# A change to a kernel

A Trainium2 kernel in raw Bass. Each change is traced through the code before it is run; then its result is given, and at the end why.

## The inputs

From the reference program:

~~~python
kernel_name = 'mk_flamingo_gated_d2_seqx_r4_04c359'
~~~

The reference program's inputs, by name, type and shape:

~~~text
x: float32 [16, 100, 256]
ctx_1024: float32 [16, 361, 256]
mask_Bx1x1xS2_ff0: float32 [16, 1, 1, 361]
g_xattn: float32 [2]
g_ffn: float32 [2]
L0_xattn_Wq: float32 [256, 1024]
L0_xattn_bq: float32 [1024]
L0_xattn_Wk: float32 [256, 1024]
L0_xattn_bk: float32 [1024]
L0_xattn_Wv: float32 [256, 1024]
L0_xattn_bv: float32 [1024]
L0_xattn_Wo: float32 [1024, 256]
L0_xattn_bo: float32 [256]
L0_xattn_ln_gamma: float32 [256]
L0_xattn_ln_beta: float32 [256]
L0_ffn_router_w: float32 [8, 256]
L0_ffn_router_b: float32 [8]
L0_ffn_lang_w: float32 [4, 256]
L0_ffn_lang_b: float32 [4]
L0_ffn_w1: float32 [8, 256, 1024]
L0_ffn_b1: float32 [8, 1024]
L0_ffn_w2: float32 [8, 1024, 256]
L0_ffn_b2: float32 [8, 256]
L1_xattn_Wq: float32 [256, 256]
L1_xattn_bq: float32 [256]
L1_xattn_Wk: float32 [256, 256]
L1_xattn_bk: float32 [256]
L1_xattn_Wv: float32 [256, 256]
L1_xattn_bv: float32 [256]
L1_xattn_Wo: float32 [256, 256]
L1_xattn_bo: float32 [256]
L1_ffn_gate_w: float32 [8, 256]
L1_ffn_up_w: float32 [8, 256, 256]
L1_ffn_up_b: float32 [8, 256]
L1_ffn_down_w: float32 [8, 256, 256]
L1_ffn_down_b: float32 [8, 256]
L1_ffn_sh_up_w: float32 [256, 256]
L1_ffn_sh_up_b: float32 [256]
L1_ffn_sh_down_w: float32 [256, 256]
L1_ffn_sh_down_b: float32 [256]
~~~

## The kernel

This version passes the check below. Parts that the changes do not touch are left out, as marked.

~~~python
from contextlib import ExitStack
import concourse.bass as bass
from concourse import mybir
F32 = mybir.dt.float32
F32R = mybir.dt.float32r
U32 = mybir.dt.uint32
ALU = mybir.AluOpType
ACT = mybir.ActivationFunctionType
AX = mybir.AxisListType
P = 128
B, S, D = 16, 100, 256
NTOK = B * S
SC = 361
H = 16
DC = D // P
# ... lines 16 to 22 left out
E = 8
# ... lines 24 to 29 left out
NR = E + 4
# ... lines 31 to 48 left out
    for sem, value in waits:
        eng.wait_ge(sem, value)
def three_pass(pe, out, left, right, first, last):
    pe.matmul(out, left[0], right[0], start=first, stop=False)
    pe.matmul(out, left[0], right[1], start=False, stop=False)
    return pe.matmul(out, left[1], right[0], start=False, stop=last)
class Core:
    pass
def allocate_persistent(nc, ctx, t):
    def sb(name, shape, dt=F32):
        return ctx.enter_context(nc.sbuf_tensor(name, shape, dt))
    t.x = sb("x_rows", [S, B, D])
    t.xT = [sb(f"xnormT_{k}", [P, DC, NTOK], F32R) for k in ("hi", "lo")]
    t.ident = sb("identity", [P, P])
    t.bias = sb("bias_cols", [P, NBIAS])
    t.bq0s = sb("bq0_scaled", [P, CH0])
    t.bq1s = sb("bq1_scaled", [P, DC])
    t.gate_rows = sb("g_rows", [S, 4])
    t.tanh_g = sb("tanh_g", [S, 4])
    t.minus_half = sb("minus_half", [S, B])
# ... lines 69 to 74 stand in the diff
        def sem(name):
            return ctx.enter_context(nc.semaphore(name))
        x_in = [sem(f"pre_x_loaded{k}") for k in range(2)]
        g_in, bias_in = sem("pre_g_loaded"), sem("pre_bias_loaded")
        pool_own, dve_own, act_own = sem("pre_pool_own"), sem("pre_dve_own"), sem("pre_act_own")
        rstd_ready, xn_ready = sem("pre_rstd_ready"), sem("pre_xn_ready")
        turned, high_ready, low_ready = sem("pre_turned"), sem("pre_high"), sem("pre_low")
        stats_ready, ident_ready = sem("pre_stats_ready"), sem("pre_ident_ready")
        weights_low, q_low = sem("pre_weights_low"), sem("pre_q_low")
        stats = ctx.enter_context(nc.sbuf_tensor("pre_stats", [S, B, 6], F32))
# ... lines 85 to 90 stand in the diff
        @block.sync
        def _(sp):
            for k in range(2):
                half = slice(k * HALF, (k + 1) * HALF)
                sp.dma_start(t.x[:, half, :], dram["x"][half].rearrange("b s d -> s b d")).then_inc(x_in[k], 16)
            sp.dma_start(t.gate_rows[:, 0:2], dram["g_xattn"].rearrange("(a g) -> a g", a=1)
                         .to_broadcast([S, 2])).then_inc(g_in, 16)
            sp.dma_start(t.gate_rows[:, 2:4], dram["g_ffn"].rearrange("(a g) -> a g", a=1)
# ... lines 99 to 104 stand in the diff
            pool.memset(t.ident[:], 0.0).then_inc(pool_own, 1)
            pool.memset(t.minus_half[:], -0.5).then_inc(pool_own, 1)
            pool.wait_ge(pool_own, 2)
            pool.affine_select(out=t.ident[:], in_=t.ident[:], compare_op=ALU.not_equal, fill=1.0,
                               base=0, pattern=[[-1, P]], channel_multiplier=1).then_inc(ident_ready, 1)
            for k in range(2):
                half = slice(k * HALF, (k + 1) * HALF)
                pool.wait_ge(stats_ready, k + 1)
                pool.tensor_scalar(var_eps[:, half], t.mv0[:, half, 1], LN_EPS, None, ALU.add)\
                    .then_inc(pool_own, 1)
                pool.wait_ge(pool_own, k + 3)
                pool.tensor_tensor(t.rstd0[:, half], var_eps[:, half], t.minus_half[:, half], ALU.pow)\
                    .then_inc(rstd_ready, 1)
            inputs.split_context_low(pool)
            for k in "kvo":
                inputs.split_low(pool, k, weights_low)
        @block.scalar
        def _(act):
            act.wait_ge(g_in, 32)
# ... lines 124 to 127 left out
            act.mul(t.bq0s[:], t.bias[:, q0:q0 + n0], DK0 ** -0.5).then_inc(act_own, 1)
            act.mul(t.bq1s[:], t.bias[:, q1:q1 + n1], -(DK1 ** -0.5)).then_inc(act_own, 1)
# ... lines 130 to 140 left out
        def _(dve):
            for k in range(2):
                dve.wait_ge(x_in[k], 16)
                for b in range(k * HALF, (k + 1) * HALF):
                    dve.bn_stats(stats[:, b, :], t.x[:, b, :]).then_inc(dve_own, 1)
                for b in range(k * HALF, (k + 1) * HALF):
                    dve.wait_ge(dve_own, b + 1)
                    ins = dve.bn_aggr(t.mv0[:, b, :], stats[:, b, :])
                ins.then_inc(stats_ready, 1)
            for b in range(B + 2):
                if b % HALF == 0 and b < B:
                    dve.wait_ge(rstd_ready, b // HALF + 1)
                    dve.wait_ge(stats_ready, b // HALF + 1)
                if b < B:
                    if b >= 4:
                        dve.wait_ge(turned, b - 3)
                    dve.tensor_scalar(xn[b % 4][:], t.x[:, b, :], t.mv0[:, b, 0:1], t.rstd0[:, b:b + 1],
                                      ALU.subtract, ALU.mult).then_inc(xn_ready, 1)
                if b >= 2:
                    c = b - 2
                    dve.wait_ge(high_ready, c + 1)
                    cols = slice(c * S, (c + 1) * S)
# ... lines 163 to 168 stand in the diff
            for b in range(B):
                pe.wait_ge(xn_ready, b + 1)
                if b >= 4:
                    pe.wait_ge(low_ready, b - 3)
                for c in range(DC):
                    ins = pe.transpose(ps[b % 4][:, c, :], xn[b % 4][:, c * P:(c + 1) * P], t.ident[0:S, 0:S])
                ins.then_inc(turned, 1)
LAG_T, LAG_V = 2, 3
RING = 3
PAIRS = B // 2
class Job:
    def __init__(self, part, kind, batch, args, step):
        self.part, self.kind, self.batch, self.args, self.step = part, kind, batch, args, step
def side_jobs0(batch, h, odd):
    nxt, prev = batch + 1, batch - 1
    jobs = []
    if h == 0:
        jobs.append(("K", batch, (CH0 - 1,)))
        if not odd:
# ... lines 188 to 246 left out
        pair = 1 if part == "middle" else PAIR_OF[part]
# ... lines 248 to 250 left out
    def of(self, part, where=None):
# ... lines 252 to 259 left out
    def before(self, job, far=RING):
# ... lines 261 to 269 left out
class AttentionInputs:
    def __init__(self, nc, ctx, t, dram, layer):
        L0 = layer == 0
        n = f"a{layer}_"
        nch = CH0 if L0 else DC
        width = nch * P
        def sb(name, shape, dt=F32):
            return ctx.enter_context(nc.sbuf_tensor(n + name, shape, dt))
        def parts(name, shape):
            return [sb(f"{name}_{k}", shape, F32R) for k in ("hi", "lo")]
        def sem(name):
            return ctx.enter_context(nc.semaphore(n + name))
        self.nc, self.t, self.dram, self.n = nc, t, dram, n
        self.L0, self.nch, self.width, self.pre = L0, nch, width, f"L{layer}_xattn_"
# ... lines 284 to 290 left out
        self.w_in = {k: sem(f"w{k}_loaded") for k in "kqvo"}
# ... lines 292 to 295 left out
    def stage(self, ctx):
        self.raw = {k: ctx.enter_context(self.nc.sbuf_tensor(f"{self.n}raw_w{k}", list(w[0].shape), F32))
                    for k, w in self.parts.items()}
    def load(self, sp):
        sp.dma_start(self.ctx_raw[:], self.dram["ctxT"][0].rearrange("(c p) s -> p c s", p=P))\
            .then_inc(self.ctx_in, 16)
        for k, raw in self.raw.items():
            sp.dma_start(raw[:], self.dram[self.pre + "W" + k].rearrange("(c p) n -> p c n", p=P))\
                .then_inc(self.w_in[k], 16)
        sp.dma_start(self.bv_rows[:], self.dram[self.pre + "bv"].to_broadcast([S, self.width]))\
            .then_inc(self.rows_in, 16)
        sp.dma_start(self.bo_rows[:], self.dram[self.pre + "bo"].to_broadcast([S, D])).then_inc(self.rows_in, 16)
        if self.L0:
            sp.dma_start(self.gamma[:], self.dram["L0_xattn_ln_gamma"].to_broadcast([S, D]))\
                .then_inc(self.rows_in, 16)
            sp.dma_start(self.beta[:], self.dram["L0_xattn_ln_beta"].to_broadcast([S, D]))\
                .then_inc(self.rows_in, 16)
# ... lines 313 to 315 left out
    def split_context_low(self, pool):
# ... lines 317 to 320 left out
        pool.tensor_tensor(self.cT[0][1][:, :, 0:SC], self.ctx_raw[:], self.cT[0][0][:, :, 0:SC].bitcast(F32),
                           ALU.subtract).then_inc(self.ctx_low, 1)
    def split_high(self, act, k):
        act.wait_ge(self.w_in[k], 16)
        act.mul(self.parts[k][0][:], self.raw[k][:], self.scale[k]).then_inc(self.w_high, 1)
    def split_low(self, eng, k, done):
        eng.wait_ge(self.w_high, "kqvo".index(k) + 1)
        if self.scale[k] == 1.0:
            ins = eng.tensor_tensor(self.parts[k][1][:], self.raw[k][:], self.parts[k][0][:].bitcast(F32),
                                    ALU.subtract)
        else:
            ins = eng.scalar_tensor_tensor(out=self.parts[k][1][:], in0=self.raw[k][:], scalar=self.scale[k],
                                           in1=self.parts[k][0][:].bitcast(F32),
                                           op0=ALU.mult, op1=ALU.subtract)
        ins.then_inc(done, 1)
def attention(nc, t, dram, layer, inputs):
    L0 = layer == 0
# ... lines 338 to 344 left out
    n = f"a{layer}_"
# ... lines 346 to 353 left out
    with ExitStack() as ctx:
        def sb(name, shape, dt=F32):
            return ctx.enter_context(nc.sbuf_tensor(n + name, shape, dt))
        def ps(name):
            return ctx.enter_context(nc.psum_tensor(n + name, [P, 512], F32))
        def parts(name, shape):
            return [sb(f"{name}_{k}", shape, F32R) for k in ("hi", "lo")]
        def sem(name):
            return ctx.enter_context(nc.semaphore(n + name))
# ... lines 363 to 404 left out
        chain, pool_chain = sem("dve_chain"), sem("pool_chain")
# ... lines 406 to 443 left out
        block = ctx.enter_context(nc.Block())
        @block.sync
        def _(sp):
# ... lines 447 to 452 left out
            def load_mask(b, k):
                wait(sp, mask_ready, b - 1)
                src = dram["mask"][b:b + 1, :] if isinstance(b, int) else dram["mask"][bass.ds(b, 1), :]
                sp.dma_start(mask_rows[k][:], src.to_broadcast([S, SC])).then_inc(mask_in[k], 16)
# ... lines 457 to 570 left out
        def _(pool):
# ... lines 572 to 590 left out
            def split_low(b, k):
                pool.wait_ge(ctx_high, b + 1)
                pool.tensor_tensor(cT[k][1][:, :, 0:SC], ctx_raw[:], cT[k][0][:, :, 0:SC].bitcast(F32),
                                   ALU.subtract).then_inc(ctx_low, 1)
# ... lines 595 to 604 left out
            def mask_queries(pair, local):
                for c in range(nch):
                    pool.wait_ge(q_parts, nch * pair + c + 1)
                    wait(pool, scores, G(pair, local, 0) - H)
                    for k in range(2):
                        src = q_part[k][:, c, local * S:(local + 1) * S].bitcast(F32)
                        ins = pool.tensor_tensor(
                            qm[local][k][:, c * hpc:(c + 1) * hpc, :],
                            src[:, None, :].to_broadcast([P, hpc, S]),
                            head_mask[:, :, None].to_broadcast([P, hpc, S]), ALU.mult)
# ... lines 615 to 659 left out
        def _(act):
            biases = {"K": t.bias[:, slice(*span(f"bk{layer}"))], "Q": t.bq0s if L0 else t.bq1s}
# ... lines 662 to 666 left out
            def probabilities(name, pair, local, h):
# ... lines 668 to 670 left out
                if L0:
                    act.activation(probs[h % 4][:, 0:SC], s_ps[h % 2][0:S, 0:SC], ACT.Exp,
                                   bias=minus_max[:, h % 4:h % 4 + 1],
                                   accum_out=row_sum[:, local, h:h + 1]).then_inc(exped, 1)
                else:
                    act.activation(probs[h % 4][:, 0:SC], logits[h % 2][:], ACT.Exp,
                                   bias=minus_max[:, h % 4:h % 4 + 1], scale=-1.0).then_inc(exped, 1)
# ... lines 678 to 683 left out
            def read(name, pair, j):
# ... lines 685 to 689 left out
                if j.kind == "K":
                    (c,) = j.args
                    ins = act.activation(kT[0 if L0 else j.batch % 2][0][:, c, :], bank[:, 0:CM], ACT.Identity,
                                         bias=biases["K"][:, c:c + 1])
                elif j.kind == "Q":
# ... lines 695 to 700 left out
                    ins = act.activation(to, bank[:, 0:m], ACT.Identity, bias=biases["Q"][:, c:c + 1])
# ... lines 702 to 730 left out
        def _(dve):
            biases = {"K": t.bias[:, slice(*span(f"bk{layer}"))], "Q": t.bq0s if L0 else t.bq1s}
            CH = 2 if L0 else 1
            def link(ins, b, k):
                ins.then_inc(chain, 1)
                wait_apart(dve, (chain, CH * b + k + 1))
# ... lines 737 to 755 left out
            def scale_o(pair, local, half):
# ... lines 757 to 764 left out
                dve.tensor_tensor(to, o[:, :, 0:dv], row_inv[:, 0:m, None].to_broadcast([S, m, dv]),
                                  ALU.mult).then_inc(o_scaled, 1)
            def read(name, pair, j):
                b = 2 * pair + j.batch
                bank = r_ps[j.n % RING]
                if j.kind == "Q" and not L0:
# ... lines 771 to 776 left out
                    dve.tensor_tensor(q_part[1][:, c, :], q_flat[:, c, :], q_part[0][:, c, :].bitcast(F32),
                                      ALU.subtract).then_inc(q_parts, 1)
# ... lines 779 to 785 left out
                if j.kind == "K":
                    (c,) = j.args
                    k = kT[0 if L0 else j.batch % 2]
                    ins = dve.scalar_tensor_tensor(out=k[1][:, c, :], in0=bank[:, 0:CM],
                                                   scalar=biases["K"][:, c:c + 1], in1=k[0][:, c, :].bitcast(F32),
                                                   op0=ALU.add, op1=ALU.subtract)
                elif j.kind == "Q":
# ... lines 793 to 795 left out
                    ins = dve.scalar_tensor_tensor(out=qT[1][:, c, at:at + m], in0=bank[:, 0:m],
                                                   scalar=biases["Q"][:, c:c + 1],
                                                   in1=qT[0][:, c, at:at + m].bitcast(F32),
                                                   op0=ALU.add, op1=ALU.subtract)
                elif j.kind == "OT":
                    c0, m = (4 * j.args[0], 4) if L0 else (0, DC)
                    ins = dve.tensor_tensor(oT[1][:, c0:c0 + m, :],
                                            bank[:, 0:m * S].rearrange("p (c s) -> p c s", s=S),
                                            oT[0][:, c0:c0 + m, :].bitcast(F32), ALU.subtract)
# ... lines 805 to 814 left out
                elif j.kind == "XT":
                    ins = dve.tensor_tensor(t.xT[1][:, :, xcols(b)],
                                            bank[:, 0:DC * S].rearrange("p (c s) -> p c s", s=S),
                                            t.xT[0][:, :, xcols(b)].bitcast(F32), ALU.subtract)
                ins.then_inc(job_dve, 1)
            def mean_var(k, rows, b, at, out):
                link(dve.bn_stats(stats[:, k, :], rows), b, at)
                dve.bn_aggr(mv[:, k, :], stats[:, k, :]).then_inc(out, 1)
            def part(name, pair):
# ... lines 824 to 827 left out
                for local, h in steps(name):
# ... lines 829 to 838 left out
                    if p is not None:
                        if L0 and h == 5:
# ... lines 841 to 843 left out
                            dve.tensor_scalar(xn_bo[:], brow(p), m, r, ALU.subtract, ALU.mult)\
# ... lines 845 to 847 left out
                        if L0 and h == 11:
                            dve.wait_ge(y_rstd, p + 1)
                            dve.tensor_scalar(z[:], y[:], mv[:, 0, 0:1], rstd[:, 0:1], ALU.subtract, ALU.mult)\
                               .then_inc(z_ready, 1)
                        if h == (12 if L0 else 11):
                            wait_apart(dve, (x_ready, p + 1))
                            mean_var(1, brow(p), p, 1 if L0 else 0, x_stats)
                        if h == 13:
                            dve.wait_ge(x_rstd, p + 1)
                            dve.tensor_scalar(t.xn[:], brow(p), mv[:, 1, 0:1], rstd[:, 1:2],
                                              ALU.subtract, ALU.mult).then_inc(xn_ready, 1)
                    for j in plan.of(name, (local, h)):
                        read(name, pair, j)
            walk(dve, part)
class Router:
    LAST = 8
    def __init__(self, nc, ctx, t, dram, layer, banks):
        def sb(name, shape, dt=F32):
            return ctx.enter_context(nc.sbuf_tensor(n + name, shape, dt))
        def sem(name):
            return ctx.enter_context(nc.semaphore(n + name))
# ... lines 869 to 877 stand in the diff
        self.lang = sb("lang", [S, B, 4])
        self.mix = sb("mix", [S, B, 4])
        self.one = sb("one_per_token", [S, B])
        self.inv = sb("inverse", [S, B])
# ... lines 882 to 909 stand in the diff
            for d in range(DC):
                ins = three_pass(pe, self.banks[c % 2][0:self.nr, 0:TC], [x[:, d, :] for x in self.w],
                                 [x[:, d, c * TC:(c + 1) * TC] for x in self.t.xT], d == 0, d == DC - 1)
            ins.then_inc(self.logits_done, 1)
    def turn_logits(self, pe):
        pe.wait_ge(self.logits_read, NTC)
        for b in range(B):
            ins = pe.transpose(self.banks[0][0:S, b * self.nr:(b + 1) * self.nr],
                               self.logitT[:, b * S:(b + 1) * S], self.t.ident[0:self.nr, 0:self.nr])
        ins.then_inc(self.logit_turned, 1)
    def turn_gates(self, pe, chunks):
        pe.wait_ge(self.gates_ready, 1)
        for c in chunks:
            if c >= 2:
                pe.wait_ge(self.gatesT_ready, c - 1)
            for j in range(BPC):
                ins = pe.transpose(self.banks[c % 2][0:E, j * S:(j + 1) * S], self.gates[:, BPC * c + j, :],
                                   self.t.ident[0:S, 0:S])
            ins.then_inc(self.gates_turned, 1)
    def exponents(self, act, k):
# ... lines 930 to 944 stand in the diff
            dve.tensor_copy(self.logitT[:, c * TC:(c + 1) * TC], self.banks[c % 2][0:self.nr, 0:TC])\
                .then_inc(self.logits_read, 1)
    def copy_gates(self, dve, chunks):
        for c in chunks:
            dve.wait_ge(self.gates_turned, c + 1)
            dve.tensor_copy(self.t.gatesT[:, c * TC:(c + 1) * TC], self.banks[c % 2][0:E, 0:TC])\
                .then_inc(self.gatesT_ready, 1)
    def link(self, dve, ins):
        ins.then_inc(self.chain, 1)
        self.links += 1
        dve.wait_ge(self.chain, self.links)
    def softmax_start(self, dve, to, x, m):
        self.link(dve, dve.tensor_reduce(self.one[:], x, AX.X, ALU.max))
        dve.tensor_tensor(to, x, self.per_token(self.one, m), ALU.subtract).then_inc(self.ask_exp, 1)
    def softmax_end(self, dve, x, m, k):
        dve.wait_ge(self.exp_done, k + 1)
        self.link(dve, dve.tensor_reduce(self.one[:], x, AX.X, ALU.add))
        self.link(dve, dve.reciprocal(self.inv[:], self.one[:]))
        self.link(dve, dve.tensor_tensor(x, x, self.per_token(self.inv, m), ALU.mult))
    @staticmethod
    def per_token(x, m):
        return x[:, :, None].to_broadcast([S, B, m])
    def stage(self, dve, k):
        L0, logit, mix, lang, prob, top = self.layer == 0, self.logit, self.mix, self.lang, self.prob, self.top
        turned = self.banks[0][0:S, 0:B * self.nr].rearrange("s (b e) -> s b e", e=self.nr)
        if k == 0:
            dve.wait_ge(self.logit_turned, 1)
            if L0:
                self.link(dve, dve.tensor_tensor(
                    logit[:], turned, self.bias[:, None, :].to_broadcast([S, B, self.nr]), ALU.add))
                self.softmax_start(dve, lang[:], logit[:, :, E:NR], 4)
            else:
                self.link(dve, dve.tensor_copy(logit[:], turned))
        if L0 and k == 1:
            self.softmax_end(dve, lang[:], 4, 0)
            self.link(dve, dve.tensor_tensor(mix[:, :, 0:3], lang[:, :, 0:3], lang[:, :, 1:4], ALU.add))
            self.link(dve, dve.tensor_copy(mix[:, :, 3:4], lang[:, :, 3:4]))
        if k == 2:
            if L0:
# ... lines 984 to 986 left out
                self.link(dve, ins)
# ... lines 988 to 990 left out
        if k == 4:
            for b in range(B):
                ins = dve.max(top[:, b, :], prob[:, b, :])
            self.link(dve, ins)
        if k == 5:
            for b in range(B):
                ins = dve.max_index(self.index[:, b, :], top[:, b, :], prob[:, b, :])
            self.link(dve, ins)
        if k == 6:
            dve.tensor_copy(self.index_f[:], self.index[:, :, 0:2])
            self.link(dve, dve.tensor_tensor(self.one[:], top[:, :, 0], top[:, :, 1], ALU.add))
            if not L0:
                self.link(dve, dve.tensor_scalar(self.one[:], self.one[:], 1e-20, None, ALU.add))
            self.link(dve, dve.reciprocal(self.inv[:], self.one[:]))
        if k == 7:
            dve.tensor_tensor(top[:, :, 0:2], top[:, :, 0:2], self.per_token(self.inv, 2), ALU.mult)
            for i in range(2):
                ins = dve.tensor_tensor(self.hit[i][:], self.iota[:, None, :].to_broadcast([S, B, E]),
                                        self.per_token(self.index_f[:, :, i], E), ALU.is_equal)
            self.link(dve, ins)
        if k == 8:
            for i in range(2):
                ins = dve.tensor_tensor(self.hit[i][:], self.hit[i][:], self.per_token(top[:, :, i], E), ALU.mult)
            self.link(dve, ins)
            dve.tensor_tensor(self.gates[:], self.hit[0][:], self.hit[1][:], ALU.add).then_inc(self.gates_ready, 1)
LAG_Y = 2
def experts0(nc, t, dram, closing):
    STEPS = NTC * HC0
    n = "e0_"
    with ExitStack() as ctx:
        def sb(name, shape, dt=F32):
            return ctx.enter_context(nc.sbuf_tensor(n + name, shape, dt))
        def ps(name):
            return ctx.enter_context(nc.psum_tensor(n + name, [P, 512], F32))
        def sem(name):
            return ctx.enter_context(nc.semaphore(n + name))
        w1 = [[sb(f"w1_{k}{p}", [P, DC, HID0], F32R) for p in ("hi", "lo")] for k in range(2)]
        w2 = [[sb(f"w2_{k}{p}", [P, HC0, D], F32R) for p in ("hi", "lo")] for k in range(2)]
        raw = [sb(f"w_raw{k}", [P, 1024]) for k in range(4)]
        b2 = sb("b2_rows", [E, D])
        gate = [sb(f"gate{k}", [P, NTOK]) for k in range(2)]
        h = [sb(f"hidden{k}", [P, TC]) for k in range(4)]
        h_parts = [[sb(f"hidden{k}{p}", [P, TC], F32R) for p in ("hi", "lo")] for k in range(4)]
# ... lines 1034 to 1038 left out
        w_high, w_low, b2_in = sem("w_high"), sem("w_low"), sem("b2_loaded")
# ... lines 1040 to 1043 left out
        router = Router(nc, ctx, t, dram, 0, spare)
        block = ctx.enter_context(nc.Block())
# ... lines 1046 to 1062 left out
            part("tail", E // 2)
        def steps(name):
            return [(e, c, k) for e in range(2) for c in range(NTC) for k in range(HC0)]
        def step_no(pair, e, c, k):
            return 2 * STEPS * pair + STEPS * e + HC0 * c + k
        @block.sync
        def _(sp):
            def load(e, k):
                wait(sp, w_low, 4 * e + k - 3)
                e_ = slice(e, e + 1) if isinstance(e, int) else bass.ds(e, 1)
                if k < 2:
                    sp.dma_start(raw[k][:], dram["L0_ffn_w1"][e_, k * P:(k + 1) * P, :]
                                 .rearrange("a p n -> (a p) n")).then_inc(raw_in[k], 16)
                else:
                    rows = slice((k - 2) * 4 * P, (k - 1) * 4 * P)
                    sp.dma_start(raw[k][:].rearrange("p (c d) -> p c d", d=D),
                                 dram["L0_ffn_w2"][e_, rows, :].rearrange("a (c p) d -> p (a c) d", p=P))\
                        .then_inc(raw_in[k], 16)
            def load_gate(e, slot):
# ... lines 1082 to 1088 stand in the diff
            for k in range(4):
                load(1, k)
            router.store_gates(sp)
            load_gate(0, 0)
            load_gate(1, 1)
            with sp.Fori(1, E // 2) as i:
                for e in range(2):
                    load_gate(2 * i + e, e)
                    for k in range(4):
                        load(2 * i + e, k)
        def w_piece(slot, k):
            return [x[:, k, :] for x in w1[slot]] if k < 2 else [x[:, (k - 2) * 4:(k - 1) * 4, :] for x in w2[slot]]
        def raw_piece(k):
            return raw[k][:] if k < 2 else raw[k][:].rearrange("p (c d) -> p c d", d=D)
        @block.gpsimd
        def _(pool):
            def low(e, slot, k):
                pool.wait_ge(w_high, 4 * e + k + 1)
                to = w_piece(slot, k)
                pool.tensor_tensor(to[1], raw_piece(k), to[0].bitcast(F32), ALU.subtract).then_inc(w_low, 1)
# ... lines 1109 to 1137 left out
        def _(act):
# ... lines 1139 to 1144 left out
            def part(name, pair):
                for e, c, k in steps(name):
                    if (b := closed_at(name, STEPS * e + HC0 * c + k, 4)) is not None:
                        closing.high(act, b)
                    if name == "tail":
                        continue
                    s = step_no(pair, e, c, k)
                    wait_apart(act, (hidden, s + 1), (split, s - 3))
                    at = (2 * pair + e) * HC0 + k
                    b = t.bias[:, at:at + 1] if isinstance(at, int) else t.bias[:, bass.ds(at, 1)]
                    act.activation(h[k % 4][:], h_ps[k % 2][:, 0:TC], ACT.Gelu, bias=b).then_inc(activated, 1)
                    if k == 5 and not (name == "last" and e == 1):
                        high_of(2 * pair + e + 1, 1 - e, c)
                    if name == "first" and s in EXP_AT:
                        router.exponents(act, EXP_AT[s])
                    if name == "first" and s - 1 in INIT_AT:
                        c = INIT_AT[s - 1]
                        act.wait_ge(init_done, c + 1)
                        for d in range(DC):
                            ins = act.copy(t.accT[:, d, c * TC:(c + 1) * TC], spare[d][:, 0:TC])
                            ins.then_inc(init_read, 1)
# ... lines 1166 to 1172 stand in the diff
                    closing.low(dve, b)
                if (b := closed_at(name, s, 2)) is not None:
                    closing.norm(dve, b)
                if (b := closed_at(name, s, 1)) is not None:
                    closing.add_to_x(dve, b)
            def read_y(pair, e, c):
                m = NTC * (2 * pair + e) + c
                dve.wait_ge(y_done, HC0 * (m + 1))
                dve.wait_ge(gate_in[e % 2], 16 * (pair + 1 + e // 2))
                wait(dve, summed, m)
                for d in range(DC):
                    ins = dve.tensor_tensor(gated[d][:], y_ps[c % 2][d][:, 0:TC],
                                            gate[e % 2][:, c * TC:(c + 1) * TC], ALU.mult)
                ins.then_inc(y_read, 1)
            def part(name, pair):
                for e, c, k in steps(name):
                    if name == "tail":
                        close(name, STEPS * e + HC0 * c + k)
                        if (e, c, k) == (0, 0, 1):
# ... lines 1192 to 1194 left out
                    if name == "first" and s in COPY_AT:
                        router.copy_gates(dve, COPY_AT[s])
# ... lines 1197 to 1200 left out
                    dve.tensor_tensor(h_parts[k % 4][1][:], h[k % 4][:], h_parts[k % 4][0][:].bitcast(F32),
                                      ALU.subtract).then_inc(split, 1)
# ... lines 1203 to 1205 left out
                        read_y(pair, 0, 0)
                    if name == "first" and s in STAGE_AT:
                        router.stage(dve, STAGE_AT[s])
                    close(name, STEPS * e + HC0 * c + k)
            walk(dve, part)
        @block.tensor
        def _(pe):
            router.logits(pe)
            router.turn_logits(pe)
            def start_sums(c):
                if c == 0:
                    pe.wait_ge(b2_in, 16)
                    pe.wait_ge(router.gatesT_ready, NTC)
                wait(pe, init_read, DC * c)
                for d in range(DC):
                    ins = pe.matmul(spare[d][:, 0:TC], b2[:, d * P:(d + 1) * P],
                                    t.gatesT[:, c * TC:(c + 1) * TC], start=True, stop=True)
                ins.then_inc(init_done, 1)
# ... lines 1224 to 1230 stand in the diff
                                     [x[:, d, c * TC:(c + 1) * TC] for x in t.xT], d == 0, d == DC - 1)
                ins.then_inc(hidden, 1)
            def output_of(pair, e, c, k):
# ... lines 1234 to 1239 stand in the diff
                    ins = three_pass(pe, y_ps[c % 2][d][:, 0:TC], [x[:, k, d * P:(d + 1) * P] for x in w2[e % 2]],
                                     [x[:] for x in h_parts[k % 4]], k == 0, k == HC0 - 1)
                ins.then_inc(y_done, 1)
            def part(name, pair):
                for e, c, k in steps(name):
                    s = STEPS * e + HC0 * c + k
                    if name != "tail":
                        hidden_of(pair, e, c, k)
                    if (b := closed_at(name, s, 0)) is not None:
                        pe.wait_ge(summed, NTC * (E - 1) + b // BPC + 1)
                        closing.turn_y(pe, b)
                    if (b := closed_at(name, s, 3)) is not None:
                        closing.turn_x(pe, b)
                    back = STEPS * e + HC0 * c + k - LAG_Y
                    if name == "first" and back < 0 or name == "tail" and back >= 0:
                        continue
                    output_of(pair, back // STEPS, back % STEPS // HC0, back % HC0)
                    if name == "first" and s in TURN_AT:
                        router.turn_gates(pe, TURN_AT[s])
# ... lines 1259 to 1261 left out
class Closing:
    def __init__(self, nc, ctx, t):
        n = "c_"
        def sb(name, shape):
            return ctx.enter_context(nc.sbuf_tensor(n + name, shape, F32))
        def sem(name):
            return ctx.enter_context(nc.semaphore(n + name))
# ... lines 1269 to 1305 left out
    def norm(self, dve, i):
        dve.wait_ge(self.root_done, i + 1)
        wait(dve, self.x_turned, i - 1)
        dve.tensor_scalar(self.xn[i % 2][:], self.t.x[:, i, :], self.mv[i % 4][:, 0:1],
                          self.rstd[:, i % 4:i % 4 + 1], ALU.subtract, ALU.mult).then_inc(self.xn_done, 1)
# ... lines 1311 to 1324 left out
    def low(self, dve, i):
        cols = slice(i * S, (i + 1) * S)
        dve.wait_ge(self.high_done, i + 1)
        dve.tensor_tensor(self.t.xT[1][:, :, cols], self.turned(i), self.t.xT[0][:, :, cols].bitcast(F32),
                          ALU.subtract).then_inc(self.low_done, 1)
N_CLOSED = 10
def close_layer0(nc, t, closing, inputs):
    with ExitStack() as ctx:
        banks = [ctx.enter_context(nc.psum_tensor(f"c_ps{k}", [P, 512], F32)) for k in range(6)]
        closing.use(banks[0:3], banks[3:6])
        weights_low, q_low = (ctx.enter_context(nc.semaphore(k)) for k in ("c_weights_low", "c_q_low"))
        inputs.stage(ctx)
        block = ctx.enter_context(nc.Block())
        L2, L3 = 2, 3
        @block.sync
        def _(sp):
            inputs.load(sp)
# ... lines 1342 to 1373 left out
def experts1(nc, t, dram, out):
# ... lines 1375 to 1378 left out
    with ExitStack() as ctx:
        def sb(name, shape, dt=F32):
            return ctx.enter_context(nc.sbuf_tensor(n + name, shape, dt))
        def ps(name):
            return ctx.enter_context(nc.psum_tensor(n + name, [P, 512], F32))
        def sem(name):
            return ctx.enter_context(nc.semaphore(n + name))
        w = [sb(f"w_{p}", [P, NE, W], F32R) for p in ("hi", "lo")]
        raw = [sb(f"w_raw{k}", [P, W]) for k in range(4)]
        b2 = sb("b2_rows", [E, D])
# ... lines 1389 to 1391 left out
        h_parts = [[sb(f"hidden{k}{p}", [P, TC], F32R) for p in ("hi", "lo")] for k in range(3)]
# ... lines 1393 to 1397 left out
        w_high, b2_in = sem("w_high"), sem("b2_loaded")
        w_low = {"pool": sem("w_low_pool"), "dve": sem("w_low_dve")}
# ... lines 1400 to 1404 left out
        def load_gates(sp, c):
            wait(sp, gated, E * HC1 * (c - 1))
            sp.dma_start(gate[c % 2][:], dram["gates"][None, :, c * TC:(c + 1) * TC].to_broadcast([P, E, TC]))\
                .then_inc(gate_in[c % 2], 16)
        ON_DVE = (2, 5, 8)
        def low_made(e):
            who = "dve" if e in ON_DVE else "pool"
            return w_low[who], sum((x in ON_DVE) == (who == "dve") for x in range(e + 1))
        def low_of(eng, e):
            eng.wait_ge(w_high, e + 1)
            eng.tensor_tensor(w[1][:, e, :], raw[e % 4][:], w[0][:, e, :].bitcast(F32), ALU.subtract)\
                .then_inc(low_made(e)[0], 1)
        router = Router(nc, ctx, t, dram, 1, h_ps)
        with nc.Block() as block:
            @block.sync
            def _(sp):
                def load(e):
                    if e >= 4:
                        sp.wait_ge(*low_made(e - 4))
                    r = raw[e % 4]
                    a = dram["L1_ffn_up_w"][e] if e < E else dram["L1_ffn_sh_up_w"]
                    b = dram["L1_ffn_down_w"][e] if e < E else dram["L1_ffn_sh_down_w"]
                    sp.dma_start(r[:, 0:DC * HID1].rearrange("p (c n) -> p c n", c=DC),
# ... lines 1428 to 1435 stand in the diff
                for c in range(2):
                    load_gates(sp, c)
            @block.gpsimd
            def _(pool):
                for e in range(NE):
                    if e not in ON_DVE:
                        low_of(pool, e)
            @block.scalar
            def _(act):
                def high_of(e):
                    act.wait_ge(raw_in[e % 4], raw_before + 32 * (e // 4 + 1))
                    act.copy(w[0][:, e, :], raw[e % 4][:]).then_inc(w_high, 1)
                for e in range(NE):
                    if e == 4:
                        router.exponents(act, 0)
# ... lines 1451 to 1457 stand in the diff
                    router.stage(dve, k)
                router.copy_gates(dve, range(NTC))
                for e in ON_DVE[1:]:
                    low_of(dve, e)
            @block.tensor
            def _(pe):
                router.logits(pe)
                router.turn_logits(pe)
                router.turn_gates(pe, range(NTC))
        block = ctx.enter_context(nc.Block())
        up = [x[:, :, 0:DC * HID1].rearrange("p e (c n) -> p e c n", c=DC) for x in w]
        down = [x[:, :, DC * HID1:W].rearrange("p e (c n) -> p e c n", c=HC1) for x in w]
        OUT_STEPS = [6, 8, 10, 12]
        def walk(eng, part):
            part("first", 0)
            part("middle", 1)
            part("middle", 2)
            part("last", NTC - 1)
            part("tail", NTC)
# ... lines 1477 to 1488 left out
        def _(act):
            def read_y(c):
# ... lines 1491 to 1493 left out
                for d in range(DC):
                    ins = act.activation(yT[:, d, :], y_ps[c % 2][d][:, 0:TC], ACT.Identity,
                                         bias=t.bias[:, at + d:at + d + 1])
                ins.then_inc(y_read, 1)
            def part(name, c):
                for i, k in steps if name != "tail" else ():
# ... lines 1500 to 1503 left out
                    act.activation(h[s % 3][:], h_ps[s % 3][:, 0:TC], ACT.Silu,
                                   bias=t.bias[:, at:at + 1]).then_inc(activated, 1)
# ... lines 1506 to 1511 left out
        def _(dve):
# ... lines 1513 to 1516 left out
            def part(name, c):
                for i, k in steps if name != "tail" else ():
# ... lines 1519 to 1530 left out
                    dve.tensor_tensor(h_parts[s % 3][1][:], src[:], h_parts[s % 3][0][:].bitcast(F32),
                                      ALU.subtract).then_inc(split, 1)
# ... lines 1533 to 1539 left out
        def _(pe):
            pe.wait_ge(b2_in, 16)
# ... lines 1542 to 1548 left out
            def output_of(c, i, k):
                s, e = STEPS * c + HC1 * i + k, expert(i)
                if i == 0 and k == 0:
                    wait(pe, y_read, c - 1)
                    for d in range(DC):
                        pe.matmul(y_ps[c % 2][d][:, 0:TC], b2[:, d * P:(d + 1) * P],
# ... lines 1555 to 1581 left out
def flamingo_layers(nc, dram, out):
    t = Core()
    with ExitStack() as persistent:
# ... lines 1585 to 1589 left out
        with ExitStack() as ctx:
            t.accT = ctx.enter_context(nc.sbuf_tensor("accT", [P, DC, NTOK], F32))
            closing = Closing(nc, ctx, t)
            with ExitStack() as gates:
                t.gatesT = gates.enter_context(nc.sbuf_tensor("gatesT0", [E, NTOK], F32))
# ... lines 1595 to 1598 left out
        with ExitStack() as ctx:
            t.gatesT = ctx.enter_context(nc.sbuf_tensor("gatesT1", [E, NTOK], F32))
            experts1(nc, t, dram, out)
_PLAIN = ["x", "g_xattn", "g_ffn"] + [f"L{l}_xattn_W{k}" for l in range(2) for k in "qkvo"] + [
    "L0_ffn_w1", "L0_ffn_w2", "L0_ffn_b2", "L1_ffn_up_w", "L1_ffn_down_w", "L1_ffn_down_b",
    "L1_ffn_sh_up_w", "L1_ffn_sh_down_w"]
_ROWS = ["L0_xattn_bv", "L0_xattn_bo", "L0_xattn_ln_gamma", "L0_xattn_ln_beta", "L1_xattn_bv", "L1_xattn_bo"]
def kernel(**inputs):
# ... lines 1607 to 1620 left out
    sent["router_bias"] = _np.concatenate([a["L0_ffn_router_b"], a["L0_ffn_lang_b"]]).reshape(1, NR)
    sent["router1"] = a["L1_ffn_gate_w"].T
    nc = _bacc.Bacc("TRN2", target_bir_lowering=False, num_devices=1)
    arrays, dram = {}, {}
    for name, v in sent.items():
        v = _np.ascontiguousarray(v)
        arrays[f"in_{name}_dram"] = v
        dram[name] = nc.dram_tensor(f"in_{name}_dram", v.shape, _mybir.dt.from_np(v.dtype), kind="ExternalInput").ap()
    dram["gates"] = nc.dram_tensor("gates_scratch", (E, NTOK), _mybir.dt.float32, kind="Internal").ap()
# ... lines 1630 to 1633 left out
~~~

## The check

Each version is built for the chip and then run in the instruction-level simulator with its race detector on. The run must end, and the outputs must be finite and agree with the reference within bounds. A version can fail by a data race, a semaphore race, a deadlock, NaN or inf, wrong values, a read of memory that it has not written, or a refusal by the build. The simulator fills memory that was never written with NaN and refuses most reads of bytes that still belong to an earlier tile.

## Change 1, to the kernel above

~~~diff
--- before.py
+++ after.py
@@ -69,6 +69,10 @@
     t.mv0 = sb("mean_var0", [S, B, 2])
     t.rstd0 = sb("rstd0", [S, B])
     t.xn = sb("xnorm_rows", [S, D])
+    t.router_w = [[sb(f"router{layer}_w_{k}", [P, DC, nr], F32R) for k in ("hi", "lo")]
+                  for layer, nr in enumerate((NR, E))]
+    t.router_bias = sb("router_bias_rows", [S, NR])
+    t.iota = sb("iota", [S, E])
     t.raw_in = [ctx.enter_context(nc.semaphore(f"raw_in{k}")) for k in range(4)]
 def prepare(nc, t, dram, inputs):
     with ExitStack() as ctx:
@@ -85,6 +89,9 @@
         var_eps = ctx.enter_context(nc.sbuf_tensor("pre_var_eps", [S, B], F32))
         xn = [ctx.enter_context(nc.sbuf_tensor(f"pre_xn{k}", [S, D], F32)) for k in range(4)]
         ps = [ctx.enter_context(nc.psum_tensor(f"pre_ps{k}", [P, DC, S], F32)) for k in range(4)]
+        router_raw = [ctx.enter_context(nc.sbuf_tensor(f"pre_router{k}", list(t.router_w[k][0].shape), F32))
+                      for k in range(2)]
+        router_in, router_high, router_low = sem("pre_router_loaded"), sem("pre_router_high"), sem("pre_router_low")
         inputs.stage(ctx)
         HALF = B // 2
         block = ctx.enter_context(nc.Block())
@@ -99,6 +106,10 @@
                          .to_broadcast([S, 2])).then_inc(g_in, 16)
             sp.dma_start(t.bias[:], dram["bias_cols"]).then_inc(bias_in, 16)
             inputs.load(sp)
+            for k in range(2):
+                sp.dma_start(router_raw[k][:], dram[f"router{k}"].rearrange("(c p) e -> p c e", p=P))\
+                    .then_inc(router_in, 16)
+            sp.dma_start(t.router_bias[:], dram["router_bias"].to_broadcast([S, NR])).then_inc(router_in, 16)
             sp.wait_ge(inputs.rows_in, 64)
         @block.gpsimd
         def _(pool):
@@ -163,6 +174,15 @@
                     dve.tensor_tensor(t.xT[1][:, :, cols], ps[c % 4][:], t.xT[0][:, :, cols].bitcast(F32),
                                       ALU.subtract).then_inc(low_ready, 1)
             inputs.split_low(dve, "q", q_low)
+            for e in range(E):
+                dve.memset(t.iota[:, e:e + 1], float(e))
+            dve.wait_ge(router_in, 48)
+            for k in range(2):
+                dve.tensor_copy(t.router_w[k][0][:], router_raw[k][:]).then_inc(router_high, 1)
+            for k in range(2):
+                dve.wait_ge(router_high, k + 1)
+                dve.tensor_tensor(t.router_w[k][1][:], router_raw[k][:], t.router_w[k][0][:].bitcast(F32),
+                                  ALU.subtract).then_inc(router_low, 1)
         @block.tensor
         def _(pe):
             pe.wait_ge(ident_ready, 1)
@@ -869,9 +889,7 @@
         n = f"r{layer}_"
         self.t, self.dram, self.layer, self.banks = t, dram, layer, banks
         self.nr = nr = NR if layer == 0 else E
-        self.w_raw = sb("w_raw", [P, DC, nr])
-        self.w = [sb(f"w_{k}", [P, DC, nr], F32R) for k in ("hi", "lo")]
-        self.bias = sb("bias_rows", [S, nr])
+        self.w, self.bias, self.iota = t.router_w[layer], t.router_bias, t.iota
         self.logitT = sb("logitT", [nr, NTOK])
         self.logit = sb("logit", [S, B, nr])
         self.prob = sb("prob", [S, B, E])
@@ -882,28 +900,20 @@
         self.top = sb("top8", [S, B, E])
         self.index = sb("index", [S, B, E], U32)
         self.index_f = sb("index_f", [S, B, 2])
-        self.iota = sb("iota", [S, E])
         self.hit = [sb(f"hit{k}", [S, B, E]) for k in range(2)]
         self.gates = sb("gates", [S, B, E])
-        self.w_in, self.w_split, self.chain = sem("w_loaded"), sem("w_split"), sem("dve_chain")
+        self.chain = sem("dve_chain")
         self.logits_done, self.logits_read, self.logit_turned = (
             sem("logits_done"), sem("logits_read"), sem("logit_turned"))
         self.ask_exp, self.exp_done = sem("ask_exp"), sem("exp_done")
         self.gates_ready, self.gates_turned, self.gatesT_ready, self.gates_out = (
             sem("gates_ready"), sem("gates_turned"), sem("gatesT_ready"), sem("gates_stored"))
         self.links = 0
-    def load(self, sp):
-        sp.dma_start(self.w_raw[:], self.dram[f"router{self.layer}"].rearrange("(c p) e -> p c e", p=P))\
-            .then_inc(self.w_in, 16)
-        if self.layer == 0:
-            sp.dma_start(self.bias[:], self.dram["router_bias"].to_broadcast([S, self.nr]))\
-                .then_inc(self.w_in, 16)
     def store_gates(self, sp):
         sp.wait_ge(self.gatesT_ready, NTC)
         sp.dma_start(self.dram["gates"], self.t.gatesT[:]).then_inc(self.gates_out, 16)
         sp.wait_ge(self.gates_out, 16)
     def logits(self, pe):
-        pe.wait_ge(self.w_split, 2)
         for c in range(NTC):
             if c >= 2:
                 pe.wait_ge(self.logits_read, c - 1)
@@ -930,15 +940,6 @@
         act.wait_ge(self.ask_exp, k + 1)
         x = self.lang if self.layer == 0 and k == 0 else self.prob
         act.activation(x[:], x[:], ACT.Exp).then_inc(self.exp_done, 1)
-    def split_weights(self, dve):
-        for e in range(E):
-            ins = dve.memset(self.iota[:, e:e + 1], float(e))
-        self.link(dve, ins)
-        dve.wait_ge(self.w_in, 32 if self.layer == 0 else 16)
-        dve.tensor_copy(self.w[0][:], self.w_raw[:]).then_inc(self.w_split, 1)
-        dve.wait_ge(self.w_split, 1)
-        dve.tensor_tensor(self.w[1][:], self.w_raw[:], self.w[0][:].bitcast(F32), ALU.subtract)\
-            .then_inc(self.w_split, 1)
     def copy_logits(self, dve):
         for c in range(NTC):
             dve.wait_ge(self.logits_done, c + 1)
@@ -1082,7 +1083,6 @@
                 wait(sp, y_read, NTC * (e - 1))
                 src = dram["gates"][e:e + 1, :] if isinstance(e, int) else dram["gates"][bass.ds(e, 1), :]
                 sp.dma_start(gate[slot][:], src.to_broadcast([P, NTOK])).then_inc(gate_in[slot], 16)
-            router.load(sp)
             for k in range(4):
                 load(0, k)
             sp.dma_start(b2[:], dram["L0_ffn_b2"]).then_inc(b2_in, 16)
@@ -1166,7 +1166,6 @@
             walk(act, part)
         @block.vector
         def _(dve):
-            router.split_weights(dve)
             router.copy_logits(dve)
             def close(name, s):
                 if (b := closed_at(name, s, 4)) is not None:
@@ -1224,7 +1223,7 @@
             def hidden_of(pair, e, c, k):
                 s = step_no(pair, e, c, k)
                 if c == 0 and k == 0:
-                    pe.wait_ge(w_low, 4 * (2 * pair + e + 1))
+                    pe.wait_ge(w_low, 4 * (2 * pair + e) + 2)
                 wait(pe, activated, s - 1)
                 for d in range(DC):
                     ins = three_pass(pe, h_ps[k % 2][:, 0:TC], [x[:, d, k * P:(k + 1) * P] for x in w1[e]],
@@ -1234,6 +1233,8 @@
                 s = step_no(pair, e, c, k)
                 m = NTC * (2 * pair + e) + c
                 pe.wait_ge(split, s + 1)
+                if c == 0 and k == 0:
+                    pe.wait_ge(w_low, 4 * (2 * pair + e + 1))
                 if k == 0:
                     wait(pe, y_read, m - 1)
                 for d in range(DC):
@@ -1428,8 +1429,7 @@
                                  a.rearrange("(c p) n -> p c n", p=P)).then_inc(raw_in[e % 4], 16)
                     sp.dma_start(r[:, DC * HID1:W].rearrange("p (c n) -> p c n", c=HC1),
                                  b.rearrange("(c p) n -> p c n", p=P)).then_inc(raw_in[e % 4], 16)
-                router.load(sp)
-                sp.dma_start(b2[:], dram["L1_ffn_down_b"]).then_inc(b2_in, 16)
+                    sp.dma_start(b2[:], dram["L1_ffn_down_b"]).then_inc(b2_in, 16)
                 for e in range(NE):
                     load(e)
                 router.store_gates(sp)
@@ -1451,7 +1451,6 @@
                     high_of(e)
             @block.vector
             def _(dve):
-                router.split_weights(dve)
                 router.copy_logits(dve)
                 low_of(dve, ON_DVE[0])
                 for k in range(Router.LAST + 1):
~~~

### Trace

1. Hunks in the diff's order.
- Persistent: `t.router_w` (two layers, hi/lo, [128, 2, 12] and [128, 2, 8]), `t.router_bias` [100, 12], `t.iota` [100, 8].
- prepare: `router_raw` of two tiles, semaphores `router_in`, `router_high`, `router_low`.
- prepare sync: three new DMAs onto `router_in`, placed after `inputs.load(sp)`.
- prepare vector: iota memsets, a wait for 48, two copies, two subtracts.
- Router: `self.w`, `self.bias`, `self.iota` become aliases; `w_in`, `w_split`, `load`, `split_weights` and the wait on `w_split` go away.
- experts0: `router.load` and `split_weights` removed; `hidden_of` waits for `4 * (2 * pair + e) + 2`; `output_of` gains `4 * (2 * pair + e + 1)`.
- experts1: `router.load` removed; the `b2` DMA has new indentation; `split_weights` removed.

2. New prepare DMAs. `router_raw[0]` is [128, 2, 12], and `router0` viewed as `"(c p) e -> p c e"` with p=128 has the same shape, since the old Router loaded it with the same view. `router_raw[1]` is [128, 2, 8] against `router1`. The bias is [100, 12] from a [1, 12] row. Three increments of 16 make 48, and `dve.wait_ge(router_in, 48)` asks for exactly the sum. No partial sum satisfies it, so mixing of the three completions is harmless.

3. Could DVE block something by that wait? It stands after the 18-trip loop and `split_low(dve, "q", q_low)`. The SP queue issues the three DMAs before `sp.wait_ge(inputs.rows_in, 64)` and none of them waits on DVE. No cycle arises.

4. Same-engine order on DVE. The copies write `router_w[k][0]` and increment `router_high` to 1 and 2. The subtract for k=0 waits for 1, for k=1 waits for 2. The Vector engine page of the Trainium skill warns that a same-engine read after write needs a semaphore; `dve.wait_ge(router_high, k + 1)` supplies it, and the only incrementers are these two in-order copies. Operands are SBUF, F32 and F32R bitcast to F32, all starting at partition 0.

5. Iota memsets carry no increment now. The reader is `router.stage` at k == 7, two blocks later at least. Nothing in prepare reads iota. The same block boundary is what orders `t.xT[1]` into later matmuls, with the final `low_ready` values unwaited inside the block (PE stops at b-3 = 12 of 16). The boundary therefore has to drain DVE, and `router_w`, written earlier than the end of that stream, sits behind the same boundary.

6. `logits(pe)` without `w_split`: it reads `self.w` = `t.router_w[layer]`, hi and lo both written in prepare for both layers. Layer 1 binds `router_bias` of 12 columns but uses bias only under `if L0`. Names match. Removed semaphores `w_in` and `w_split` have no remaining printed wait. `link` counts from `self.links = 0` with a chain now first incremented in `stage`, so the first wait is for 1. Consistent.

7. experts0 weight wait. Pool increments `w_low` in the order of pieces, so value 4n+2 for expert n means pieces 0 and 1, which `w_piece` maps to `x[:, 0, :]` and `x[:, 1, :]` of w1. `hidden_of` reads `x[:, d, ...]` of w1 for d = 0, 1 only. Expert 0: wait 2; expert 1: wait 6; expert 7: wait 30. The w2 pieces are read by `output_of`, whose first call for an expert has c == 0 and k == 0 and waits for 4, 8, ..., 32.

8. Negative `back` in that new condition: at s=0 in a middle trip, back = -2, `back // STEPS` is -1, `back % STEPS` is STEPS-2, so c is the last chunk and the new wait is not emitted. At s=2, back=0 gives e=0, c=0, k=0, and it is emitted. At s = STEPS + 2 it is e=1. Every expert gets one. Could the later wait deadlock? Pieces of expert n+1 are made high during expert n at k == 5, ahead of its use; the body of `high_of` is left out, but the total asked for is the same value PE formerly waited for two steps earlier. No new cycle.

9. Space: persistent growth is 2·96 + 2·64 + 48 + 32 = 400 bytes per partition, partly given back in experts0 and experts1. The total cannot be formed from the printed lines.

10. experts1 sync. The context line above is `sp.dma_start(r[:, DC * HID1:W]...` at the depth of the body of `def load(e)`. The added line `sp.dma_start(b2[:], dram["L1_ffn_down_b"]).then_inc(b2_in, 16)` stands at that same depth, whereas the removed one stood at the depth of `for e in range(NE):`. So the DMA now belongs to `load(e)` and is issued on every call. Question: is it issued more than once, and does anything separate the copies?

11. By hand: `for e in range(NE): load(e)`. Loads of experts up to index 8 exist, since `ON_DVE = (2, 5, 8)` and the shared weights come when `e < E` (8) fails, so there are nine calls. load(0): no wait, two DMAs into raw[0], then b2 written, `b2_in` heads to 16. load(1): no wait since e < 4, two DMAs into raw[1], then all of b2 written again, `b2_in` heads to 32. The same for e = 2 and 3. At e = 4 the wait is `low_made(0)`, which follows the raw[0] DMAs, not any b2 DMA. Nothing waits on `b2_in` in the SP stream.

12. Is a DMA ordered after an earlier one on the same queue? The DMA page of the Trainium skill says no: a later descriptor's completion does not show that the earlier one has finished writing, and only the completion semaphore orders them. So the second write of b2 is unordered with the first: two writes to the same SBUF bytes. The bytes are identical, so values stay right, but the accesses conflict.

13. The reader: `pe.wait_ge(b2_in, 16)` in the second block, then `pe.matmul(y_ps..., b2[...])`. Nine DMAs give up to 144, and 16 can be reached by partial increments of several. The same page warns about two in-flight DMAs sharing one semaphore. This is a further fault, on the semaphore, met later than the double write.

14. Weighing: prepare and experts0 hold on the printed lines; the failure lies in experts1. The overlapping writes to b2 by load(0) and load(1) exist on every schedule and come before PE's wait on `b2_in`, so a data race is the forecast, with the ambiguous `b2_in` wait as the second possibility.

Verdict before the run: it fails with a data race (chance of passing: 5 in 100).

### Result

The version failed with a data race.

~~~text
RaceCondition: Single-core race (core 0)
WRITE(e1_b2_rows) without proper synchronization with prior op WRITE(e1_b2_rows) that updates e1_b2_loaded to 16, but this WRITE only waited on e1_b2_loaded >= 0. Both are SDMA packets (numbered per (queue, engine) ring, over the whole run, in the order their producers registered them): prior is packets on HWDGE queue of SP (qSPDynamicHW) engines 0,1,2,3,4,5,6,7 (#114 on engine 0); current is packets on HWDGE queue of SP (qSPDynamicHW) engines 0,1,2,3,4,5,6,7 (#117 on engine 0): same ring (engine 0), but no packet from #114 up to (not including) #117 carries DMB or WB, and a bit on the later p [cut]
Prior Instruction I-15306 :  SP DMACopy out=[dt.float32@e1_b2_rows_set:[[256, 8], [1, 256]]] in=[dt.float32@in_L1_ffn_down_b_dram_set:[[256, 8], [1, 256]]] queue=qSPDynamicHW mode=Copy oob_is_err=True cce_op=AluOpType.bypass single_packet=False ant_dge_precooked=True  update:S[e1_b2_loaded]+=16
Current Instruction I-15309 :  SP DMACopy out=[dt.float32@e1_b2_rows_set:[[256, 8], [1, 256]]] in=[dt.float32@in_L1_ffn_down_b_dram_set:[[256, 8], [1, 256]]] queue=qSPDynamicHW mode=Copy oob_is_err=True cce_op=AluOpType.bypass single_packet=False ant_dge_precooked=True  update:S[e1_b2_loaded]+=16
~~~

## Trying a fix

Steps 10 to 12 of the trace found this fault. I-15306 and I-15309 are the `b2` DMAs of two successive `load` calls, three packets apart (#114, #117), both adding 16 to `e1_b2_loaded` with a wait of 0. The load belongs outside `load(e)`, issued once.

~~~diff
--- before.py
+++ after.py
@@ -1430,5 +1430,5 @@
                     sp.dma_start(r[:, DC * HID1:W].rearrange("p (c n) -> p c n", c=HC1),
                                  b.rearrange("(c p) n -> p c n", p=P)).then_inc(raw_in[e % 4], 16)
-                    sp.dma_start(b2[:], dram["L1_ffn_down_b"]).then_inc(b2_in, 16)
+                sp.dma_start(b2[:], dram["L1_ffn_down_b"]).then_inc(b2_in, 16)
                 for e in range(NE):
                     load(e)
~~~

With the DMA at the depth of the loop, `b2` is written once and `b2_in` ends at 16, the count that `pe.wait_ge(b2_in, 16)` asks for. No semaphore or space is added. What remains open is what the race hid: layer 1's router reading weights prepared much earlier. The prepare and experts0 parts ran before the race was met and raised nothing, which weighs for a pass. Chance of passing: 92 in 100.

The patched version passed the check.

The pass confirms that issuing the `b2` DMA once removes the race; the patched version was not run on a chip. It cures the fault: the repeated DMAs themselves are gone, no wait is added, and `b2_in` again ends at the 16 that PE asks for. Nothing of the change is given up, since the router preparation and the split `w_low` waits stay. The printed lines show no second place with this slip.

## Why change 1 failed

The deciding rule stands in the Trainium skill's DMA page and in the message: one ring does not order two DMA writes; a wait for the first one's completion semaphore does. Before the change the line stood in front of the loop, so there was one write of `b2` and nothing to order it against.

On a chip this looks like a checker's objection only (not run). All copies bring the same bytes. Two DMAs on 8 engines could meet `b2_in` 16 early, but SP waits for `low_made(4)`, which follows expert 4's `raw_in`. By the DMA page that strongly ordered increment lands after the engine's earlier `b2` writes, and the matmuls come in the later block.

The trace in hindsight. Steps 10 to 12 decided it: the depth of the line, the unwaited first calls and the unordered queue.

Step 5 is false in "`router_w`, written earlier than the end of that stream": the `router_w` copies and subtracts are the last DVE instructions of the block, after the last `low_ready` increment. The conclusion there leaned on the block boundary.

Step 11's nine calls, and 144 in step 13, rest on an inference, since the definition of `NE` is left out. The shared `b2_in`, which step 13 calls a further fault, was not reported in the failing run, and by the paragraph on the chip above it would not let the matmuls read `b2` too early there; it is absent from the patched version, whose single DMA gives exactly 16. That version's pass settles the doubts about prepare, `w_low` and space for the simulator and build.

To carry over. When a diff removes a call and re-indents the DMA beside it next to a local function, check which body now owns that DMA, and count its issues and the waits between them.
